# A change to a kernel

A Trainium2 kernel in raw Bass. Each change is traced through the code before it is run; then its result is given, and at the end why.

## The inputs

From the reference program:

~~~python
kernel_name = 'mk_decoder_postln_d2_seqx_r4_847a3f'
~~~

The reference program's inputs, by name, type and shape:

~~~text
x: float32 [16, 128, 512]
ctx_512: float32 [16, 128, 128]
L0_attn_wq: float32 [512, 512]
L0_attn_bq: float32 [512]
L0_attn_wk: float32 [128, 512]
L0_attn_bk: float32 [128]
L0_attn_wv: float32 [128, 512]
L0_attn_bv: float32 [128]
L0_attn_wo: float32 [512, 512]
L0_attn_bo: float32 [512]
L0_xattn_Wq: float32 [2048, 512]
L0_xattn_w_kc_q: float32 [16, 128, 384]
L0_xattn_w_kc_kv: float32 [16, 128, 128]
L0_xattn_W_qr: float32 [16, 384, 64]
L0_xattn_W_kr: float32 [16, 128, 64]
L0_xattn_Wo: float32 [512, 2048]
L0_ffn_w1: float32 [1408, 512]
L0_ffn_w2: float32 [1408, 512]
L0_ffn_w3: float32 [512, 1408]
L1_attn_Wqkv: float32 [512, 1536]
L1_attn_bqkv: float32 [1536]
L1_attn_Wout: float32 [512, 512]
L1_attn_bout: float32 [512]
L1_attn_slopes: float32 [16]
L1_xattn_Wq: float32 [512, 512]
L1_xattn_Wkv_expand: float32 [1024, 128]
L1_xattn_Wout: float32 [512, 512]
L1_ffn_gate_weight: float32 [8, 512]
L1_ffn_gate_up_weights: float32 [8, 704, 512]
L1_ffn_down_weights: float32 [8, 512, 352]
L1_ffn_shared_gate_up: float32 [1408, 512]
L1_ffn_shared_down: float32 [512, 704]
~~~

## The kernel

This version passes the check below. Parts that the changes do not touch are left out, as marked.

~~~python
import concourse.bass as bass
from concourse import mybir
from contextlib import ExitStack
F32 = mybir.dt.float32
F32R = mybir.dt.float32r
U32 = mybir.dt.uint32
ALU = mybir.AluOpType
ACT = mybir.ActivationFunctionType
AX = mybir.AxisListType.X
P = 128
B = 16
DM = 512
C = DM // P
GT = 4
G = B // GT
N = GT * P
H = 16
D = DM // H
KV = 4
XH = 16
XR = 64
XQ = 384
# ... lines 23 to 30 stand in the diff
NE = E + 2
FT = [128, 128, 96]
EPS = 1e-5
class Shared:
    pass
class Stats:
    def __init__(self, sb, i):
        self.six, self.mv = sb(f"six{i}", [P, 6]), sb(f"mv{i}", [P, 2])
        self.ve, self.rs, self.spare = sb(f"ve{i}", [P, 1]), sb(f"rs{i}", [P, 1]), sb(f"spare{i}", [P, 2])
class Transposer:
    def __init__(self, S, xth, xtl, sem):
        self.S, self.xth, self.xtl = S, xth, xtl
        self.full, self.hi, self.lo = sem("xt_full"), sem("xt_hi"), sem("xt_lo")
    def on_pe(self, pe):
        S = self.S
# ... lines 46 to 54 left out
    def on_dve(self, dve, t):
        dve.wait_ge(self.hi, t + 1)
        cols = slice(t * P, (t + 1) * P)
        dve.tensor_tensor(self.xtl[:, :, cols], four(self.S.bank[t % 2]), f32(self.xth[:, :, cols]),
                          ALU.subtract).then_inc(self.lo, 1)
class Chain:
    def __init__(self, eng, sem):
        self.eng, self.sem, self.base, self.k = eng, sem, 0, 0
# ... lines 63 to 66 left out
    def link(self, ins):
        self.eng.wait_ge(self.sem, self.mark(ins))
# ... lines 69 to 72 left out
def products(pe, out, wh, wl, xh, xl, first, last, **kw):
    pe.matmul(out, wh, xh, start=first, stop=False, **kw)
    pe.matmul(out, wh, xl, start=False, stop=False, **kw)
    return pe.matmul(out, wl, xh, start=False, stop=last, **kw)
class Phase:
    def __init__(self, nc, name):
        self.nc, self.name, self.ctx, self.sems = nc, name, ExitStack(), []
    def __enter__(self):
        return self
    def sb(self, name, shape, dt=F32):
        return self.ctx.enter_context(self.nc.sbuf_tensor(f"{self.name}_{name}", shape, dt))
    def sem(self, name):
        self.sems.append(self.ctx.enter_context(self.nc.semaphore(f"{self.name}_{name}")))
        return self.sems[-1]
# ... lines 87 to 94 left out
def four(bank):
    return bank[:, :].rearrange("p (c n) -> p c n", n=P)
def f32(ap):
    return ap.bitcast(F32)
def norm_stats(dve, ch, row, st, S):
    dve.tensor_copy(st.spare[:, 0:1], S.mhalf[:, :])
    ch.link(dve.bn_stats(out=st.six[:, :], in_=row))
    dve.tensor_copy(st.spare[:, 1:2], S.mhalf[:, :])
    ch.link(dve.bn_aggr(out=st.mv[:, :], in_=st.six[:, :]))
    return dve.tensor_scalar(st.ve[:, :], st.mv[:, 1:2], EPS, None, ALU.add)
def attention_phase(nc, S, kind, w):
# ... lines 106 to 112 left out
    with Phase(nc, kind) as phase:
        sb, sem = phase.sb, phase.sem
        xgh, xgl = sb("xgh", [P, C, N], F32R), sb("xgl", [P, C, N], F32R)
# ... lines 116 to 124 left out
        if soft:
            pr = sb("pr", [P, 2, 8, P])
            nb = sb("nb", [P, 2, 8])
            sums, rec = sb("sums", [P, 2, H]), sb("rec", [P, 2, H])
# ... lines 129 to 156 left out
        x_in = [sem(f"x_in{g}") for g in range(G)]
# ... lines 158 to 217 left out
        def tokens(b):
            return slice((b % GT) * P, (b % GT + 1) * P)
# ... lines 220 to 274 left out
            def split(p):
                src, hi, lo = pieces[p]
                n = src.shape[1] * src.shape[2]
                if kind == "gqa" and p < 2:
                    act.wait_ge(ws_rope, p + 1)
                else:
                    act.wait_ge(ws_in[p % 2], 16 * (p // 2 + 1))
                act.activation(flat(hi), ws[p % 2][:, 0:n], ACT.Copy).then_inc(ws_hi, 1)
# ... lines 283 to 367 left out
            def split(p):
                src, hi, lo = pieces[p]
                n = src.shape[1] * src.shape[2]
                if kind == "gqa" and p < 2:
                    rotate(p)
                dve.wait_ge(ws_hi, p + 1)
                dve.wait_ge(ws_in[p % 2], 16 * (p // 2 + 1))
                dve.tensor_tensor(flat(lo), ws[p % 2][:, 0:n], f32(flat(hi)), ALU.subtract).then_inc(ws_lo, 1)
# ... lines 376 to 559 left out
def latent_phase(nc, S, w):
    T = XH // 2
    GB = 2
    NG = B // GB
    NT = GB * P
    CB = DM + 3 * P + 3 * XR + P + DM
    with Phase(nc, "latent") as phase:
        sb, sem = phase.sb, phase.sem
# ... lines 568 to 574 left out
        xgh, xgl = sb("xgh", [P, C, NT], F32R), sb("xgl", [P, C, NT], F32R)
# ... lines 576 to 579 left out
        nb, sums, rec = sb("nb", [P, 8]), sb("sums", [P, 8]), sb("rec", [P, 8])
# ... lines 581 to 600 left out
        first = heads(0)[1:] + folds(0, 1) + heads(0)[:1] + folds(2) + ks(0, 0, 1, 2, 3) + folds(3) + qs(0, 0) + folds(4, 5, 6, 7) + qs(0, 1)
# ... lines 602 to 649 left out
        ys = {b: k + 1 for k, b in enumerate(e[1] for e in plan if e[0] == "y")}
# ... lines 651 to 799 left out
        def _(pe):
            for e in plan:
# ... lines 802 to 845 left out
                elif what == "S":
# ... lines 847 to 855 left out
                    for j in range(4):
                        for x in range(2):
                            rows = slice(XR * x, XR * (x + 1))
# ... lines 859 to 877 left out
                elif what in ("out0", "out1"):
# ... lines 879 to 884 left out
                    for j in range(4):
                        cols = slice(j * P, (j + 1) * P)
# ... lines 887 to 893 left out
def ternary_ffn_phase(nc, S, w):
    J = NF0
    with Phase(nc, "ternary") as phase:
        sb, sem = phase.sb, phase.sem
        xth, xtl = sb("xth", [P, C, B * P], F32R), sb("xtl", [P, C, B * P], F32R)
        RB = 3
        raw = sb("raw", [P, RB, 3, DM])
# ... lines 901 to 903 left out
        sg, hf = sb("sg", [P, 2, N]), sb("hf", [P, 2, N])
        hh, hl = sb("hh", [P, 2, N], F32R), sb("hl", [P, 2, N], F32R)
        st = [Stats(sb, i) for i in range(GT)]
        gate, up, yb = S.bank[0:2], S.bank[2:4], S.bank[4:8]
        raw_in = [sem(f"raw_in{b}") for b in range(RB)]
        summed, total, thr_done = sem("summed"), sem("total"), sem("thr_done")
        below_done, quant = sem("below_done"), sem("quant")
        gate_full, up_full, sig_done = sem("gate_full"), sem("up_full"), sem("sig_done")
        hf_done, hh_done, hl_done = sem("hf_done"), sem("hh_done"), sem("hl_done")
        down_done, y_free = sem("down_done"), sem("y_free")
# ... lines 914 to 943 left out
        def _(act):
            for t in range(B):
                xt.on_act(act, t)
            def body(g, first):
                for j in range(J + 1):
                    if j < J:
                        act.wait_ge(gate_full, g * J + (j + 1))
                        if j >= 2:
                            act.wait_ge(hf_done, g * J + (j - 1))
                        act.activation(sg[:, j % 2, :], gate[j % 2][:, :], ACT.Sigmoid).then_inc(sig_done, 1)
                    if j >= 1:
                        act.wait_ge(hf_done, g * J + j)
                        if j >= 3:
                            act.wait_ge(down_done, g * (J * GT) + (j - 2) * GT)
                        act.activation(hh[:, (j - 1) % 2, :], hf[:, (j - 1) % 2, :], ACT.Copy).then_inc(hh_done, 1)
            over_tokens(act, body)
        @block.vector
        def _(dve):
# ... lines 962 to 986 left out
            def body(g, first):
# ... lines 988 to 1018 left out
        def _(pe):
# ... lines 1020 to 1024 left out
            def body(g, first):
                toks = bass.ds(g * N, N)
                def ups(dst, m, j):
                    if first:
                        pe.wait_ge(quant, 3 * j + m + 1)
                    for c in range(C):
                        for n, x in enumerate((xth, xtl)):
                            a = pe.matmul(dst[:, :], wq[:, j, m, c * P:(c + 1) * P], x[:, c, toks],
                                          start=c == 0 and n == 0, stop=c == C - 1 and n == 1)
                    return a
                def down(j):
                    pe.wait_ge(hl_done, g * J + (j + 1))
                    if first:
                        pe.wait_ge(quant, 3 * j + 3)
                    for i in range(GT):
                        for n, h in enumerate((hh, hl)):
                            a = pe.matmul(yb[i][:, :], h[:, j % 2, i * P:(i + 1) * P], wq[:, j, 2, :],
                                          start=j == 0 and n == 0, stop=j == J - 1 and n == 1)
                        a.then_inc(down_done, 1)
                for j in range(J):
                    if j >= 2:
                        pe.wait_ge(sig_done, g * J + (j - 1))
                    ups(gate[j % 2], 0, j).then_inc(gate_full, 1)
                    if j >= 2:
                        pe.wait_ge(hf_done, g * J + (j - 1))
                    if j >= 2:
                        down(j - 2)
                    ups(up[j % 2], 1, j).then_inc(up_full, 1)
                down(J - 2)
                down(J - 1)
            over_tokens(pe, body)
        blocks.close()
def shared_ffn_phase(nc, S, w):
    WU, WD = 2 * F1 * C, len(FT) * DM
    WE = WU + WD
    J = len(FT)
# ... lines 1061 to 1067 stand in the diff
        gw = sb("gw", [P, C, E])
        gwh, gwl = (t[:, 0, 0:C * P].rearrange("p (c n) -> p c n", c=C) for t in (hh, hl))
# ... lines 1070 to 1084 stand in the diff
        diff_done, ex_done, router_chain = sem("diff_done"), sem("ex_done"), sem("router_chain")
        gate_full, up_full, sig_done = sem("gate_full"), sem("up_full"), sem("sig_done")
        hf_done, hh_done, hl_done = sem("hf_done"), sem("hh_done"), sem("hl_done")
        down_done, y_free = sem("down_done"), sem("y_free")
        blocks = ExitStack()
        block = blocks.enter_context(nc.Block())
        xt = Transposer(S, xth, xtl, sem)
# ... lines 1092 to 1095 left out
        def over_experts(eng, body):
            for s in range(2):
                body(s, s == 1)
        @block.sync
        def _(sp):
            sp.dma_start(gw[:, :, :], w["router"]).then_inc(gw_in, 16)
            sp.dma_start(route[:, :], w["route"]).then_inc(route_in, 16)
# ... lines 1103 to 1108 stand in the diff
            for t in range(B):
                for k in range(2):
                    at = bass.IndirectOffsetOnAxis(ap=S.pos[:, k * B + t:k * B + t + 1], axis=0)
# ... lines 1112 to 1123 stand in the diff
            act.wait_ge(gw_zero, 2)
            act.activation(gwh[:, :, 0:E], gw[:, :, :], ACT.Copy).then_inc(gw_hi, 1)
            for t in range(B):
                xt.on_act(act, t)
            act.wait_ge(raw_in, 16)
            act.activation(weh[:, 0, :], raw[:, :], ACT.Copy).then_inc(w_hi, 1)
# ... lines 1130 to 1139 stand in the diff
                    t = m * Q
                    for q in range(Q + 1):
                        if q >= 1:
                            act.wait_ge(hf_done, t + (2 * Q * s + q))
                            if q >= 3:
                                act.wait_ge(down_done, t * GT + GT * (2 * Q * s + q - 2))
                            b, r = (q - 1) % 2, FT[(q - 1) % J]
                            act.activation(hh[0:r, b, :], hf[0:r, b, :], ACT.Copy).then_inc(hh_done, 1)
                        if q < Q:
                            act.wait_ge(gate_full, t + (2 * Q * s + q + 1))
                            if q >= 2:
                                act.wait_ge(hf_done, t + (2 * Q * s + q - 1))
                            r = FT[q % J]
                            act.activation(sg[0:r, q % 2, :], gate[q % 2][0:r, :], ACT.Silu).then_inc(sig_done, 1)
            over_experts(act, body)
        @block.vector
        def _(dve):
            rc = Chain(dve, router_chain)
# ... lines 1158 to 1183 left out
            for dst, k in ((eq, 0), (lg, 1)):
                rc.link(dve.tensor_tensor(dst[:, :, :], io, b8(ixf[:, :, k]), ALU.is_equal))
            dve.tensor_scalar(before[:, :], S.dist[:, :], 0.0, None, ALU.is_gt)
            rc.link(dve.tensor_tensor(given[:, :, :], eq[:, :, :], lg[:, :, :], ALU.add))
            dve.tensor_copy(S.score[:, :], m8[:, :, 0:2])
            dve.tensor_reduce(count[:, :], given[:, :, :].rearrange("p t e -> p e t"), AX, ALU.add).then_inc(given_done, 1)
# ... lines 1190 to 1205 stand in the diff
            for k, own in ((0, eq), (1, lg)):
                a = dve.tensor_tensor(own[:, :, :], own[:, :, :], slot[:, :, :], ALU.mult)
            rc.link(a)
            for k, own in ((0, eq), (1, lg)):
                a = dve.tensor_reduce(posf[:, k, :], own[:, :, :], AX, ALU.add)
            rc.link(a)
            dve.tensor_copy(S.pos[:, :], posf[:, :, :].rearrange("p k t -> p (k t)")).then_inc(slots_done, 1)
            rc.link(dve.tensor_tensor(end[:, :], start[:, :], tiles[:, :], ALU.add))
# ... lines 1214 to 1222 stand in the diff
                with dve.Fori(0, G // 2) as m:
                    t = m * Q
                    def sums(gg):
                        if s == 0:
                            dve.wait_ge(scattered, m * (2 * 16 * 2 * GT) + (gg + 1) * 16 * 2 * GT)
                        for i in range(GT):
                            row = S.X[:, bass.ds(m * (2 * GT) + (gg * GT + i), 1), :].rearrange("p a n -> p (a n)")
                            dve.wait_ge(down_done, t * GT + GT * (2 * Q * s) + (gg * J * GT + (J - 1) * GT + i + 1))
                            dve.tensor_tensor(row, row, yb[i][:, :], ALU.add).then_inc(y_free, 1)
                    for q in range(Q + 1):
                        if q >= 1:
                            b, r = (q - 1) % 2, FT[(q - 1) % J]
                            dve.wait_ge(hh_done, t + (2 * Q * s + q))
                            dve.tensor_tensor(hl[0:r, b, :], hf[0:r, b, :], f32(hh[0:r, b, :]),
                                              ALU.subtract).then_inc(hl_done, 1)
# ... lines 1238 to 1251 left out
        def _(pe):
# ... lines 1253 to 1261 left out
            for g in range(G):
                if g >= 2:
                    pe.wait_ge(rt_copied, g - 1)
                cols = slice(g * N, (g + 1) * N)
# ... lines 1266 to 1279 left out
            def ups(dst, s, col, r, toks):
                for c in range(C):
                    m = products(pe, dst[0:r, :], up_w(weh, s, c, col, r), up_w(wel, s, c, col, r),
                                 xth[:, c, toks], xtl[:, c, toks], c == 0, c == C - 1)
                return m
            def body(s, last):
                with pe.Fori(0, G // 2) as m:
                    pe.wait_ge(w_lo, s + 1)
                    t = m * Q
                    def down(q):
                        j, r = q % J, FT[q % J]
                        pe.wait_ge(hl_done, t + (2 * Q * s + q + 1))
                        if j == 0 and q:
                            pe.wait_ge(y_free, m * (2 * GT) + (B * s + (q // J) * GT))
                        for i in range(GT):
                            cols = slice(i * P, (i + 1) * P)
                            ins = products(pe, yb[i][:, :], hh[0:r, q % 2, cols], hl[0:r, q % 2, cols],
                                           down_w(weh, s, j), down_w(wel, s, j), j == 0, j == J - 1)
                            ins.then_inc(down_done, 1)
                    for q in range(Q):
                        j = q % J
                        toks = bass.ds(m * (2 * N) + (q // J) * N, N)
                        if q >= 2:
                            pe.wait_ge(sig_done, t + (2 * Q * s + q - 1))
                        ups(gate[q % 2], s, j * P, FT[j], toks).then_inc(gate_full, 1)
                        if q >= 2:
                            pe.wait_ge(hf_done, t + (2 * Q * s + q - 1))
                        ups(up[q % 2], s, F1 + j * P, FT[j], toks).then_inc(up_full, 1)
                        if q >= 1:
                            down(q - 1)
                    down(Q - 1)
            over_experts(pe, body)
        blocks.close()
def expert_ffn_phase(nc, S, w):
# ... lines 1314 to 1384 stand in the diff
                pool.wait_ge(ve_done, t + 1)
                if t >= 2:
                    pool.wait_ge(x_done, t - 1)
                pool.tensor_tensor(out=st[t % 2].rs[:, :], in0=st[t % 2].ve[:, :], in1=S.mhalf[:, :],
# ... lines 1389 to 1450 stand in the diff
                               bias=shift[:, t % 2:t % 2 + 1]).then_inc(x_done, 1)
# ... lines 1452 to 1493 stand in the diff
                    dve.wait_ge(x_done, t - 1)
                dve.scalar_tensor_tensor(out=shift[:, t % 2:t % 2 + 1], in0=st[t % 2].mv[:, 0:1], scalar=-1.0,
                                         in1=st[t % 2].rs[:, :], op0=ALU.mult, op1=ALU.mult).then_inc(shift_done, 1)
# ... lines 1497 to 1506 stand in the diff
                dve.wait_ge(yg_used, 2 * t + 2)
                norm_stats(dve, ch, S.X[:, t, :], st[t % 2], S).then_inc(ve_done, 1)
# ... lines 1509 to 1563 stand in the diff
        S = Shared()
        def sb(n, shape, dt=F32):
            return ctx.enter_context(nc.sbuf_tensor(n, shape, dt))
        S.psum = ctx.enter_context(nc.psum_tensor("banks", [P, 8, N], F32))
        S.bank = [S.psum[:, i, :] for i in range(8)]
        S.X = sb("X", [P, B, DM])
# ... lines 1570 to 1585 stand in the diff
            @block.sync
            def _(sp):
                for dst, src in tables:
                    sp.dma_start(dst[:, :], src).then_inc(loaded, 16)
                sp.wait_ge(loaded, 16 * len(tables))
            @block.vector
# ... lines 1592 to 1597 left out
        if phases >= 2:
            latent_phase(nc, S, a["latent"])
        if phases >= 3:
            ternary_ffn_phase(nc, S, a["ternary"])
        if phases >= 4:
            attention_phase(nc, S, "decay", a["attn1"])
# ... lines 1604 to 1612 stand in the diff
            with nc.Block() as block:
                dbg = ctx.enter_context(nc.semaphore("dbg"))
                @block.sync
                def _(sp):
                    sp.dma_start(S.out_dram, S.X[:, :, :]).then_inc(dbg, 16)
                    sp.wait_ge(dbg, 16)
def layouts(i):
# ... lines 1620 to 1622 left out
    def rows(t):
        return np.ascontiguousarray(np.broadcast_to(t.reshape(1, -1), (P, t.size)))
    def cols(*ts):
# ... lines 1626 to 1649 left out
    up = [lay(i[f"L0_ffn_{k}"].T).reshape(P, C, NF0, P).transpose(0, 2, 1, 3).reshape(P, NF0, DM) for k in ("w1", "w2")]
    o["ternary.w"] = np.stack(up + [lay(i["L0_ffn_w3"].T)], 2)
    gu, dn = i["L1_ffn_gate_up_weights"], i["L1_ffn_down_weights"]
    sg, sd = i["L1_ffn_shared_gate_up"].reshape(2, 2, F1, DM), i["L1_ffn_shared_down"].reshape(DM, 2, F1)
# ... lines 1654 to 1662 left out
def tables():
# ... lines 1664 to 1667 left out
    def rope(pos, inv, repeat):
# ... lines 1669 to 1671 left out
        sn[:, :e.shape[1] // 2] *= -1
        return np.stack([np.cos(e), sn])
    r = rope(np.arange(H), inv, False)
    q = r.reshape(2, KV, H // KV, D).transpose(0, 2, 1, 3).reshape(2, DM)
    qk = np.concatenate([q, r[:, :KV].reshape(2, P)], 1)
    cols = np.concatenate([qk.reshape(2, 5, P), np.zeros((2, 3, P), f)], 1).transpose(2, 0, 1)
# ... lines 1678 to 1685 stand in the diff
         "kv_rope": rope(t, invk, True).transpose(1, 0, 2)}
    return {k: np.ascontiguousarray(v.astype(f)) for k, v in o.items()}
def kernel(**inputs):
    import concourse.bacc as bacc
    import numpy as np
    from concourse.bass_utils import run_bass_kernel_spmd
# ... lines 1692 to 1701 left out
~~~

## The check

Each version is built for the chip and then run in the instruction-level simulator with its race detector on. The run must end, and the outputs must be finite and agree with the reference within bounds. A version can fail by a data race, a semaphore race, a deadlock, NaN or inf, wrong values, a read of memory that it has not written, or a refusal by the build. The simulator fills memory that was never written with NaN and refuses most reads of bytes that still belong to an earlier tile.

## Change 1, to the kernel above

~~~diff
--- before.py
+++ after.py
@@ -23,8 +23,8 @@
 F0 = 1408
 NF0 = F0 // P
 E = 8
-ST = 2
-SN = ST * P
+SN = P
+MOST = B * P // SN
 TILES = (2 * B * P - E) // SN + E
 SLOTS = TILES * SN
 F1 = 352
@@ -1061,7 +1061,8 @@
     Q = 2 * J
     with Phase(nc, "shared") as phase:
         sb, sem = phase.sb, phase.sem
-        xth, xtl = sb("xth", [P, C, B * P], F32R), sb("xtl", [P, C, B * P], F32R)
+        xth = S.ring3[:, 0:C * B * P].rearrange("p (c n) -> p c n", c=C)
+        xtl = sb("xtl", [P, C, B * P], F32R)
         raw, weh, wel = S.raw, S.weh, S.wel
         sg, hf = sb("sg", [P, 2, N]), sb("hf", [P, 2, N])
         hh, hl = sb("hh", [P, 2, N], F32R), sb("hl", [P, 2, N], F32R)
@@ -1070,15 +1071,17 @@
         lg, ex, m8, eq = (sb(n, [P, B, E]) for n in ("lg", "ex", "m8", "eq"))
         ix, ixf = sb("ix", [P, B, E], U32), sb("ixf", [P, B, E])
         mx, rec = sb("mx", [P, B]), sb("rec", [P, B])
-        route = sb("route", [P, E + E * E + TILES + 1])
-        before, given = sb("before", [P, P]), sb("given", [P, B, E])
+        route = sb("route", [P, MOST + E * E + TILES])
+        scratch = sb("scratch", [P, 3, P])
+        before, past = scratch[:, 0, :], scratch[:, :, :].rearrange("p a n -> p (a n)")[:, 0:TILES * E].rearrange("p (i e) -> p i e", e=E)
+        given, slot = (scratch[:, k, :].rearrange("p (t e) -> p t e", e=E) for k in (1, 2))
         count, tiles, start, end = (sb(n, [P, E]) for n in ("count", "tiles", "start", "end"))
-        pairs, slot = sb("pairs", [P, E, E]), sb("slot", [P, B, E])
-        posf, past, owner = sb("posf", [P, 2, B]), sb("past", [P, TILES, E]), sb("owner", [P, TILES])
+        pairs = sb("pairs", [P, E, MOST])
+        posf, owner = sb("posf", [P, 2, B]), sb("owner", [P, TILES])
+        turns = sb("turns", [P, 2, TILES])
         gate, up, yb = S.bank[0:2], S.bank[2:4], S.bank[4:8]
         raw_in, w_hi, w_lo = sem("raw_in"), sem("w_hi"), sem("w_lo")
         route_in, given_done, ranked = sem("route_in"), sem("given_done"), sem("ranked")
-        tile_in = sem("tile_in")
         slots_done, rows_done, scattered = sem("slots_done"), sem("rows_done"), sem("scattered")
         gw_in, gw_zero, gw_hi, gw_lo = sem("gw_in"), sem("gw_zero"), sem("gw_hi"), sem("gw_lo")
         rt_full, rt_copied, lg_full = sem("rt_full"), sem("rt_copied"), sem("lg_full")
@@ -1103,6 +1106,8 @@
             sp.dma_start(raw[:, :], w["experts"][E * P:(E + 1) * P, :]).then_inc(raw_in, 16)
             sp.wait_ge(w_lo, 1)
             sp.dma_start(raw[:, :], w["experts"][(E + 1) * P:(E + 2) * P, :]).then_inc(raw_in, 16)
+            sp.wait_ge(w_lo, 2)
+            sp.dma_start(raw[:, :], w["experts"][0:P, :]).then_inc(raw_in, 16)
         @block.gpsimd
         def _(pool):
             pool.wait_ge(slots_done, 1)
@@ -1112,12 +1117,6 @@
                     pool.indirect_dma_start(S.x_slots, at, S.X[:, t, :], None).then_inc(scattered, 16)
                 if t % GT == GT - 1:
                     pool.wait_ge(scattered, 16 * 2 * (t + 1))
-            pool.wait_ge(rows_done, 1)
-            for i in range(2):
-                pool.wait_ge(w_lo, i + 2)
-                rows = bass.IndirectOffsetOnAxis(ap=S.weight_rows[:, i:i + 1], axis=0)
-                pool.indirect_dma_start(raw[:, :], None, w["experts"], rows).then_inc(tile_in, 16)
-                pool.wait_ge(tile_in, 16 * (i + 1))
         @block.scalar
         def _(act):
             act.wait_ge(gw_in, 16)
@@ -1130,10 +1129,7 @@
             act.wait_ge(diff_done, 1)
             act.activation(ex[:, :, :], lg[:, :, :], ACT.Exp).then_inc(ex_done, 1)
             def body(s, last):
-                if s == 0:
-                    act.wait_ge(raw_in, 32)
-                else:
-                    act.wait_ge(tile_in, 16)
+                act.wait_ge(raw_in, 32 + 16 * s)
                 act.wait_ge(gate_full, 2 * Q * s + 1)
                 act.activation(weh[:, 1 - s, :], raw[:, :], ACT.Copy).then_inc(w_hi, 1)
                 with act.Fori(0, G // 2) as m:
@@ -1190,16 +1186,15 @@
             dve.wait_ge(w_hi, 1)
             dve.tensor_tensor(wel[:, 0, :], raw[:, :], f32(weh[:, 0, :]), ALU.subtract).then_inc(w_lo, 1)
             dve.wait_ge(route_in, 16)
-            steps = route[:, 0:E].unsqueeze(1).broadcast_to((P, E, E))
-            earlier = route[:, E:E + E * E].rearrange("p (a b) -> p a b", b=E)
-            tile_ids = route[:, E + E * E:E + E * E + TILES]
-            e8 = lambda t: t[:, :].unsqueeze(2).broadcast_to((P, E, E))
+            steps = route[:, 0:MOST].unsqueeze(1).broadcast_to((P, E, MOST))
+            earlier = route[:, MOST:MOST + E * E].rearrange("p (a b) -> p a b", b=E)
+            tile_ids = route[:, MOST + E * E:MOST + E * E + TILES]
             dve.wait_ge(ranked, 1)
             rc.link(dve.tensor_copy(end[:, :], yb[1][:, 0:E]))
-            rc.link(dve.tensor_tensor(pairs[:, :, :], e8(end), steps, ALU.is_gt))
+            rc.link(dve.tensor_tensor(pairs[:, :, :], end[:, :].unsqueeze(2).broadcast_to((P, E, MOST)), steps, ALU.is_gt))
             rc.link(dve.tensor_reduce(tiles[:, :], pairs[:, :, :], AX, ALU.add))
-            rc.link(dve.tensor_tensor(pairs[:, :, :], earlier, tiles[:, :].unsqueeze(1).broadcast_to((P, E, E)), ALU.mult))
-            rc.link(dve.tensor_reduce(start[:, :], pairs[:, :, :], AX, ALU.add))
+            rc.link(dve.tensor_tensor(pairs[:, :, 0:E], earlier, tiles[:, :].unsqueeze(1).broadcast_to((P, E, E)), ALU.mult))
+            rc.link(dve.tensor_reduce(start[:, :], pairs[:, :, 0:E], AX, ALU.add))
             rc.link(dve.scalar_tensor_tensor(out=slot[:, :, :], in0=start[:, :].unsqueeze(1).broadcast_to((P, B, E)),
                                              scalar=float(SN), in1=yb[0][:, 0:B * E].rearrange("p (t e) -> p t e", e=E),
                                              op0=ALU.mult, op1=ALU.add))
@@ -1214,9 +1209,15 @@
             rc.link(dve.tensor_tensor(past[:, :, :], tile_ids.unsqueeze(2).broadcast_to((P, TILES, E)),
                                       end[:, :].unsqueeze(1).broadcast_to((P, TILES, E)), ALU.is_ge))
             rc.link(dve.tensor_reduce(owner[:, :], past[:, :, :], AX, ALU.add))
-            rc.link(dve.tensor_scalar(owner[:, :], owner[:, :], E - 1.0, float(P), ALU.min, ALU.mult))
-            p_id = route[:, E + E * E + TILES:E + E * E + TILES + 1]
-            dve.tensor_scalar(S.weight_rows[:, :], owner[:, :], p_id, None, ALU.add).then_inc(rows_done, 1)
+            rc.link(dve.tensor_scalar(owner[:, :], owner[:, :], E - 1.0, None, ALU.min))
+            for k in range(2):
+                a = dve.tensor_scalar(turns[:, k, :], owner[:, :], 3.0 * k + 3.0, -3.0, ALU.is_ge, ALU.mult)
+            rc.link(a)
+            rc.link(dve.tensor_tensor(turns[:, 0, :], turns[:, 0, :], turns[:, 1, :], ALU.add))
+            dve.tensor_tensor(S.ring[:, :], owner[:, :], turns[:, 0, :], ALU.add).then_inc(rows_done, 1)
+            dve.tensor_scalar(S.owner1[:, :], owner[:, :], 1.0, None, ALU.add).then_inc(rows_done, 1)
+            dve.tensor_scalar(S.free_at[:, :], end[:, :], 1.0, None, ALU.add).then_inc(rows_done, 1)
+            dve.wait_ge(rows_done, 3)
             def body(s, last):
                 dve.wait_ge(w_hi, s + 2)
                 dve.tensor_tensor(wel[:, 1 - s, :], raw[:, :], f32(weh[:, 1 - s, :]), ALU.subtract).then_inc(w_lo, 1)
@@ -1314,71 +1315,82 @@
     WU, WD = 2 * F1 * C, len(FT) * DM
     WE = WU + WD
     J = len(FT)
-    PIECES = [slice(0, WU // 2), slice(WU // 2, WU), slice(WU, WE)]
-    NP = len(PIECES)
-    GB = 4
+    HW = J * P
+    PIECES = [slice(i * WE // 3, (i + 1) * WE // 3) for i in range(3)]
+    NX = 4
     with Phase(nc, "expert") as phase:
         sb, sem = phase.sb, phase.sem
-        raw = [sb("raw", [P, WE]), S.raw]
+        raw = [S.raw, sb("raw", [P, WE])]
         weh, wel = S.weh, S.wel
-        xin = sb("xin", [P, 2, ST * DM])
-        xgh, xgl = sb("xgh", [P, 2, C, SN], F32R), sb("xgl", [P, 2, C, SN], F32R)
-        sg, hf = sb("sg", [P, 2, SN]), sb("hf", [P, 2, SN])
-        hh, hl = sb("hh", [P, 2, SN], F32R), sb("hl", [P, 2, SN], F32R)
-        ys = sb("ys", [P, 2, ST, DM])
-        yg = sb("yg", [P, GB, DM])
+        xin = sb("xin", [P, NX, DM])
+        yg = xin
+        xgh, xgl = sb("xgh", [P, 2, C, P], F32R), sb("xgl", [P, 2, C, P], F32R)
+        sg, hf = sb("sg", [P, 2, F1]), sb("hf", [P, 2, F1])
+        hth, htl = sb("hth", [P, 2, HW], F32R), sb("htl", [P, 2, HW], F32R)
+        ys = sb("ys", [P, 2, DM])
         st = [Stats(sb, i) for i in range(2)]
-        shift = sb("shift", [P, 2])
-        gate, up, yb, tr = S.bank[0:2], S.bank[2:4], S.bank[4:6], S.bank[6:8]
+        shift, spare = sb("shift", [P, 2]), sb("spare", [P, 4])
+        gate, up, yb, tr, ht = S.bank[0:2], S.bank[2:4], S.bank[4:6], S.bank[6], S.bank[7]
+        first_in = [sem(f"first_in{b}") for b in range(2)]
         raw_in = [sem(f"raw_in{b}") for b in range(2)]
-        x_in = [sem(f"x_in{b}") for b in range(2)]
+        x_in = [sem(f"x_in{b}") for b in range(NX)]
         y_out = [sem(f"y_out{b}") for b in range(2)]
-        yg_in = [sem(f"yg_in{b}") for b in range(GB)]
-        w_hi, w_lo = sem("w_hi"), sem("w_lo")
+        yg_in = [sem(f"yg_in{b}") for b in range(NX)]
+        w_hi, w_ready, tile_done, spare_set = sem("w_hi"), sem("w_ready"), sem("tile_done"), sem("spare_set")
         tr_full, tr_hi, tr_lo = sem("tr_full"), sem("tr_hi"), sem("tr_lo")
-        gate_full, up_full, sig_done = sem("gate_full"), sem("up_full"), sem("sig_done")
-        hf_done, hh_done, hl_done = sem("hf_done"), sem("hh_done"), sem("hl_done")
-        down_done, y_copied, yg_used = sem("down_done"), sem("y_copied"), sem("yg_used")
+        gate_full, up_full, sig_done, hf_done = sem("gate_full"), sem("up_full"), sem("sig_done"), sem("hf_done")
+        ht_full, ht_hi, ht_lo = sem("ht_full"), sem("ht_hi"), sem("ht_lo")
+        y_copied, yg_used = sem("y_copied"), sem("yg_used")
         ve_done, rs_done, dve_chain = sem("ve_done"), sem("rs_done"), sem("dve_chain")
         shift_done, x_done, stored = sem("shift_done"), sem("x_done"), sem("stored")
-        def over_tiles(eng, body):
-            assert TILES % 2 == 1
-            for i in range(3):
-                body(i, i % 2, i == 0, False)
-            with eng.Fori(0, (TILES - 5) // 2) as n:
-                for s in range(2):
-                    body(n * 2 + (s + 3), (s + 3) % 2, False, False)
-            body(TILES - 2, 1, False, False)
-            body(TILES - 1, 0, False, True)
-        def at_rows(t, i):
-            v = t.rearrange("(i a p) n -> i p a n", a=ST, p=P)
-            return v[i] if isinstance(i, int) else v[bass.ds(i, 1)].rearrange("o p a n -> (o p) a n")
+        def rows(t, i):
+            return t[i * P:(i + 1) * P, :]
         blocks = ExitStack()
         block = blocks.enter_context(nc.Block())
         @block.sync
         def _(sp):
-            def load(i, b):
-                sp.dma_start(xin[:, b, :].rearrange("p (a n) -> p a n", a=ST), at_rows(S.x_slots, i)).then_inc(x_in[b], 16)
-            load(0, 0)
-            load(1, 1)
-            def body(i, b, first, last):
-                if not last and not (isinstance(i, int) and i == TILES - 2):
-                    sp.wait_ge(tr_full, i * ST + ST)
-                    load(i + 2, b)
-                sp.wait_ge(y_copied, i * ST + ST)
-                sp.dma_start(at_rows(S.y_slots, i), ys[:, b, :, :]).then_inc(y_out[b], 16)
-            over_tiles(sp, body)
-            with sp.Fori(0, G) as g:
+            def load(i):
+                sp.dma_start(xin[:, i % NX, :], rows(S.x_slots, i)).then_inc(x_in[i % NX], 16)
+            for i in range(NX):
+                load(i)
+            for e in (1, 2):
+                sp.dma_start(raw[e % 2][:, :], w["experts"][e * P:(e + 1) * P, :]).then_inc(first_in[e % 2], 16)
+            for i in range(TILES):
+                if i + NX < TILES:
+                    sp.wait_ge(tr_full, i + 1)
+                    load(i + NX)
+                sp.wait_ge(y_copied, i + 1)
+                sp.dma_start(rows(S.y_slots, i), ys[:, i % 2, :]).then_inc(y_out[i % 2], 16)
+            for g in range(G):
                 sp.wait_ge(x_done, g * GT + GT)
-                sp.dma_start(S.out_dram[:, bass.ds(g * GT, GT), :], S.X[:, bass.ds(g * GT, GT), :]).then_inc(stored, 16)
+                sp.dma_start(S.out_dram[:, g * GT:(g + 1) * GT, :], S.X[:, g * GT:(g + 1) * GT, :]).then_inc(stored, 16)
             sp.wait_ge(stored, 16 * G)
         @block.gpsimd
         def _(pool):
-            for i in range(2, TILES):
-                if i >= 3:
-                    pool.wait_ge(w_lo, (i - 2) * NP)
-                rows = bass.IndirectOffsetOnAxis(ap=S.weight_rows[:, i:i + 1], axis=0)
-                pool.indirect_dma_start(raw[i % 2][:, :], None, w["experts"], rows).then_inc(raw_in[i % 2], 16)
+            pool.memset(spare[:, 1:2], 0.0).then_inc(w_ready, 1)
+            pool.memset(spare[:, 2:3], 0.0).then_inc(tile_done, 1)
+            pool.memset(spare[:, 0:1], 0.0).then_inc(spare_set, 1)
+            pool.wait_ge(spare_set, 1)
+            for e in range(1, E):
+                b = e % 2
+                if e >= 3:
+                    free = pool.value_load(S.free_at[0:1, e - 3:e - 2], min_val=1, max_val=TILES + 1)
+                    pool.wait_ge(tile_done, free)
+                    pool.tensor_tensor(out=spare[:, 3:4], in0=spare[:, 0:1], in1=spare[:, 0:1], op=ALU.add)
+                if e < 3:
+                    pool.wait_ge(first_in[b], 16)
+                else:
+                    pool.wait_ge(raw_in[b], 16 * ((e - 1) // 2))
+                for p in range(3):
+                    pool.tensor_copy(weh[:, e % 3, PIECES[p]], raw[b][:, PIECES[p]]).then_inc(w_hi, 1)
+                for p in range(3):
+                    pool.wait_ge(w_hi, 3 * (e - 1) + p + 1)
+                    a = pool.tensor_tensor(out=wel[:, e % 3, PIECES[p]], in0=raw[b][:, PIECES[p]],
+                                           in1=f32(weh[:, e % 3, PIECES[p]]), op=ALU.subtract)
+                a.then_inc(w_ready, 1)
+                if e + 2 < E:
+                    pool.wait_ge(w_ready, e + 1)
+                    pool.dma_start(raw[b][:, :], w["experts"][(e + 2) * P:(e + 3) * P, :]).then_inc(raw_in[b], 16)
             for b in range(2):
                 pool.wait_ge(y_out[b], 16 * ((TILES + 1 - b) // 2))
             def norm(t):
@@ -1389,62 +1401,41 @@
                                    op=ALU.pow).then_inc(rs_done, 1)
             for n in range(2 * B):
                 t, k = n // 2, n % 2
-                if n >= GB:
-                    pool.wait_ge(yg_used, n - GB + 1)
+                if n >= NX:
+                    pool.wait_ge(yg_used, n - NX + 1)
                 at = bass.IndirectOffsetOnAxis(ap=S.pos[:, k * B + t:k * B + t + 1], axis=0)
-                pool.indirect_dma_start(yg[:, n % GB, :], None, S.y_slots, at).then_inc(yg_in[n % GB], 16)
-                if k == 1 and n >= GB:
+                pool.indirect_dma_start(yg[:, n % NX, :], None, S.y_slots, at).then_inc(yg_in[n % NX], 16)
+                if k == 1 and n >= NX:
                     norm(t - 2)
             norm(B - 2)
             norm(B - 1)
         @block.scalar
         def _(act):
-            def split(i, b, p):
-                if p == 0 and not (isinstance(i, int) and i == 1):
-                    act.wait_ge(raw_in[b], i * 8 + (-8 if b else 0))
-                act.activation(weh[:, b, PIECES[p]], raw[b][:, PIECES[p]], ACT.Copy).then_inc(w_hi, 1)
-            def tokens(i, b):
-                for a in range(ST):
-                    act.wait_ge(tr_full, i * ST + (a + 1))
-                    act.activation(xgh[:, b, :, a * P:(a + 1) * P], four(tr[a]), ACT.Copy).then_inc(tr_hi, 1)
-            def sums(i, b, fills):
-                for a in range(ST):
-                    act.wait_ge(down_done, i * (J * ST) + ((J - 1) * ST + a + 1))
-                    if a == 0 and fills is not None:
-                        act.wait_ge(y_out[b], fills)
-                    act.activation(ys[:, b, a, :], yb[a][:, :], ACT.Copy).then_inc(y_copied, 1)
-            tokens(0, 0)
-            def body(i, b, first, last):
-                for j in range(J):
-                    q = (b + j) % 2
-                    if not first or j >= 1:
-                        hidden(i, j - 1, 1 - q, first)
-                    if not first and j == 1:
-                        early = isinstance(i, int) and i < 3
-                        sums(i + -1, 1 - b, None if early else i * 8 + (-8 if b else -16))
-                    act.wait_ge(gate_full, i * J + (j + 1))
-                    if not first or j >= 2:
-                        act.wait_ge(hf_done, i * J + (j - 1))
-                    r = FT[j]
-                    act.activation(sg[0:r, q, :], gate[q][0:r, 0:SN], ACT.Silu).then_inc(sig_done, 1)
-                    if not last and j == 0:
-                        tokens(i + 1, 1 - b)
-                    if not last and j == 1:
-                        if not first:
-                            act.wait_ge(down_done, i * (J * ST))
-                        split(i + 1, 1 - b, 0)
-                        split(i + 1, 1 - b, 1)
-                    if not last and j == 2:
-                        split(i + 1, 1 - b, 2)
-            def hidden(i, j, q, first):
-                act.wait_ge(hf_done, i * J + (j + 1))
-                if not first or j >= 2:
-                    act.wait_ge(down_done, i * (J * ST) + (j - 1) * ST)
-                r = FT[j % J]
-                act.activation(hh[0:r, q, :], hf[0:r, q, :], ACT.Copy).then_inc(hh_done, 1)
-            over_tiles(act, body)
-            hidden(TILES - 1, J - 1, (J - 1) % 2, False)
-            sums(TILES - 1, 0, 16 * (TILES // 2))
+            def tokens(i):
+                act.wait_ge(tr_full, i + 1)
+                if i >= 2:
+                    act.wait_ge(up_full, i - 1)
+                act.activation(xgh[:, i % 2, :, :], four(tr), ACT.Copy).then_inc(tr_hi, 1)
+            def store(i):
+                act.wait_ge(tile_done, i + 2)
+                if i >= 2:
+                    act.wait_ge(y_out[i % 2], 16 * (i // 2))
+                act.activation(ys[:, i % 2, :], yb[i % 2], ACT.Copy).then_inc(y_copied, 1)
+            tokens(0)
+            for i in range(TILES):
+                act.wait_ge(gate_full, i + 1)
+                if i >= 2:
+                    act.wait_ge(hf_done, i - 1)
+                act.activation(sg[:, i % 2, :], gate[i % 2][:, 0:F1], ACT.Silu).then_inc(sig_done, 1)
+                if i + 1 < TILES:
+                    tokens(i + 1)
+                if i >= 1:
+                    store(i - 1)
+                act.wait_ge(ht_full, i + 1)
+                if i >= 2:
+                    act.wait_ge(tile_done, i)
+                act.activation(hth[:, i % 2, :], ht[:, 0:HW], ACT.Copy).then_inc(ht_hi, 1)
+            store(TILES - 1)
             for t in range(B):
                 act.wait_ge(shift_done, t + 1)
                 act.activation(S.X[:, t, :], S.X[:, t, :], ACT.Identity, scale=st[t % 2].rs[:, :],
@@ -1452,42 +1443,24 @@
         @block.vector
         def _(dve):
             ch = Chain(dve, dve_chain)
-            def split(i, b, p):
-                dve.wait_ge(w_hi, i * NP + (p + 1 - NP))
-                dve.tensor_tensor(wel[:, b, PIECES[p]], raw[b][:, PIECES[p]], f32(weh[:, b, PIECES[p]]),
-                                  ALU.subtract).then_inc(w_lo, 1)
-            def tokens(i, b):
-                for a in range(ST):
-                    dve.wait_ge(tr_hi, i * ST + (a + 1))
-                    cols = slice(a * P, (a + 1) * P)
-                    dve.tensor_tensor(xgl[:, b, :, cols], four(tr[a]), f32(xgh[:, b, :, cols]),
-                                      ALU.subtract).then_inc(tr_lo, 1)
-            def hidden(i, j, q):
-                r = FT[j % J]
-                dve.wait_ge(hh_done, i * J + (j + 1))
-                dve.tensor_tensor(hl[0:r, q, :], hf[0:r, q, :], f32(hh[0:r, q, :]), ALU.subtract).then_inc(hl_done, 1)
-            tokens(0, 0)
-            def body(i, b, first, last):
-                for j in range(J):
-                    q = (b + j) % 2
-                    r = FT[j]
-                    if not first or j >= 1:
-                        hidden(i, j - 1, 1 - q)
-                    dve.wait_ge(sig_done, i * J + (j + 1))
-                    dve.wait_ge(up_full, i * J + (j + 1))
-                    if not first or j >= 2:
-                        dve.wait_ge(hh_done, i * J + (j - 1))
-                    dve.tensor_tensor(hf[0:r, q, :], sg[0:r, q, :], up[q][0:r, 0:SN], ALU.mult).then_inc(hf_done, 1)
-                    if not last:
-                        if j == 0:
-                            tokens(i + 1, 1 - b)
-                        if j == 1:
-                            split(i + 1, 1 - b, 0)
-                            split(i + 1, 1 - b, 1)
-                        if j == 2:
-                            split(i + 1, 1 - b, 2)
-            over_tiles(dve, body)
-            hidden(TILES - 1, J - 1, (J - 1) % 2)
+            def tokens(i):
+                dve.wait_ge(tr_hi, i + 1)
+                if i >= 2:
+                    dve.wait_ge(up_full, i - 1)
+                dve.tensor_tensor(xgl[:, i % 2, :, :], four(tr), f32(xgh[:, i % 2, :, :]), ALU.subtract).then_inc(tr_lo, 1)
+            tokens(0)
+            for i in range(TILES):
+                dve.wait_ge(sig_done, i + 1)
+                dve.wait_ge(up_full, i + 1)
+                if i >= 2:
+                    dve.wait_ge(ht_full, i - 1)
+                dve.tensor_tensor(hf[:, i % 2, :], sg[:, i % 2, :], up[i % 2][:, 0:F1], ALU.mult).then_inc(hf_done, 1)
+                if i + 1 < TILES:
+                    tokens(i + 1)
+                dve.wait_ge(ht_hi, i + 1)
+                if i >= 2:
+                    dve.wait_ge(tile_done, i)
+                dve.tensor_tensor(htl[:, i % 2, :], ht[:, 0:HW], f32(hth[:, i % 2, :]), ALU.subtract).then_inc(ht_lo, 1)
             def shifts(t):
                 dve.wait_ge(rs_done, t + 1)
                 if t >= 2:
@@ -1497,10 +1470,10 @@
             for t in range(B):
                 for k in range(2):
                     n = 2 * t + k
-                    dve.wait_ge(yg_in[n % GB], 16 * (n // GB + 1))
+                    dve.wait_ge(yg_in[n % NX], 16 * (n // NX + 1))
                     if k:
                         dve.wait_ge(yg_used, n)
-                    dve.scalar_tensor_tensor(out=S.X[:, t, :], in0=yg[:, n % GB, :], scalar=S.score[:, 2 * t + k:2 * t + k + 1],
+                    dve.scalar_tensor_tensor(out=S.X[:, t, :], in0=yg[:, n % NX, :], scalar=S.score[:, 2 * t + k:2 * t + k + 1],
                                              in1=S.X[:, t, :], op0=ALU.mult, op1=ALU.add).then_inc(yg_used, 1)
                 if t >= 1:
                     shifts(t - 1)
@@ -1509,55 +1482,59 @@
             shifts(B - 1)
         @block.tensor
         def _(pe):
-            def transposes(i, b, first):
-                pe.wait_ge(x_in[b], i * 8 + (8 if b else 16))
-                for a in range(ST):
-                    if not first:
-                        pe.wait_ge(tr_lo, i * ST + (a - ST + 1))
-                    for c in range(C):
-                        m = pe.transpose(tr[a][:, c * P:(c + 1) * P], xin[:, b, a * DM + c * P:a * DM + (c + 1) * P],
-                                         S.ident[:, :])
-                    m.then_inc(tr_full, 1)
-            def ups(dst, b, col, r):
+            def owner(i):
+                ring = pe.value_load(S.ring[0:1, i:i + 1], min_val=0, max_val=2)
+                order = pe.value_load(S.owner1[0:1, i:i + 1], min_val=1, max_val=E)
+                return ring, order
+            def transposes(i):
+                pe.wait_ge(x_in[i % NX], 16 * (i // NX + 1))
+                if i:
+                    pe.wait_ge(tr_lo, i)
                 for c in range(C):
-                    at = slice(c * 2 * F1 + col, c * 2 * F1 + col + r)
-                    m = products(pe, dst[0:r, 0:SN], weh[:, b, at], wel[:, b, at], xgh[:, b, c, :], xgl[:, b, c, :],
-                                 c == 0, c == C - 1)
+                    m = pe.transpose(tr[:, c * P:(c + 1) * P], xin[:, i % NX, c * P:(c + 1) * P], S.ident[:, :])
+                m.then_inc(tr_full, 1)
+            def moving(t, ring, lo, n, r=P):
+                return t[0:r, bass.ds(ring, 1), lo:lo + n].rearrange("p a n -> p (a n)")
+            def ups(dst, i, ring, col):
+                for c in range(C):
+                    at = c * 2 * F1 + col
+                    m = products(pe, dst[:, 0:F1], xgh[:, i % 2, c, :], xgl[:, i % 2, c, :],
+                                 moving(weh, ring, at, F1), moving(wel, ring, at, F1), c == 0, c == C - 1)
                 return m
-            def down(i, j, q, b, first):
-                pe.wait_ge(hl_done, i * J + (j + 1))
-                if j == 0 and not first:
-                    pe.wait_ge(y_copied, i * ST)
-                r = FT[j]
-                for a in range(ST):
-                    cols = slice(a * P, (a + 1) * P)
-                    at = slice(WU + j * DM, WU + (j + 1) * DM)
-                    products(pe, yb[a][:, :], hh[0:r, q, cols], hl[0:r, q, cols], weh[0:r, b, at], wel[0:r, b, at],
-                             j == 0, j == J - 1).then_inc(down_done, 1)
-            transposes(0, 0, True)
-            def body(i, b, first, last):
+            def down(i, ring):
+                pe.wait_ge(ht_lo, i + 1)
+                if i >= 2:
+                    pe.wait_ge(y_copied, i - 1)
                 for j in range(J):
-                    q = (b + j) % 2
-                    if j == 0:
-                        pe.wait_ge(tr_lo, i * ST + ST)
-                        if not first:
-                            pe.wait_ge(w_lo, i * NP + (2 - NP))
-                    if not first or j >= 2:
-                        pe.wait_ge(sig_done, i * J + (j - 1))
-                    ups(gate[q], b, j * P, FT[j]).then_inc(gate_full, 1)
-                    if not first or j >= 2:
-                        pe.wait_ge(hf_done, i * J + (j - 1))
-                    ups(up[q], b, F1 + j * P, FT[j]).then_inc(up_full, 1)
-                    if j == 0 and not first:
-                        down(i + -1, J - 1, 1 - q, 1 - b, False)
-                    if j == 1 and not first:
-                        pe.wait_ge(w_lo, i * NP)
-                    if j >= 1:
-                        down(i, j - 1, 1 - q, b, first)
-                    if j == 0 and not last:
-                        transposes(i + 1, 1 - b, False)
-            over_tiles(pe, body)
-            down(TILES - 1, J - 1, (J - 1) % 2, 0, False)
+                    r, cols = FT[j], slice(j * P, (j + 1) * P)
+                    m = products(pe, yb[i % 2], hth[0:r, i % 2, cols], htl[0:r, i % 2, cols],
+                                 moving(weh, ring, WU + j * DM, DM, r), moving(wel, ring, WU + j * DM, DM, r),
+                                 j == 0, j == J - 1)
+                m.then_inc(tile_done, 1)
+            transposes(0)
+            rings = [owner(0)]
+            for i in range(TILES):
+                ring, order = rings[i]
+                pe.wait_ge(w_ready, order)
+                pe.wait_ge(tr_lo, i + 1)
+                if i >= 2:
+                    pe.wait_ge(sig_done, i - 1)
+                ups(gate[i % 2], i, ring, 0).then_inc(gate_full, 1)
+                if i >= 2:
+                    pe.wait_ge(hf_done, i - 1)
+                ups(up[i % 2], i, ring, F1).then_inc(up_full, 1)
+                if i + 1 < TILES:
+                    rings.append(owner(i + 1))
+                    transposes(i + 1)
+                if i >= 1:
+                    down(i - 1, rings[i - 1][0])
+                pe.wait_ge(hf_done, i + 1)
+                if i >= 1:
+                    pe.wait_ge(ht_lo, i)
+                for j in range(J):
+                    m = pe.transpose(ht[0:FT[j], j * P:(j + 1) * P], hf[:, i % 2, j * P:j * P + FT[j]], S.ident[:, :])
+                m.then_inc(ht_full, 1)
+            down(TILES - 1, rings[TILES - 1][0])
         blocks.close()
 def build(nc, a, out, phases=6):
     with ExitStack() as ctx:
@@ -1570,16 +1547,18 @@
         S.ident, S.ones_f = sb("ident", [P, P]), sb("ones_f", [P, P])
         S.mhalf, S.iota = sb("mhalf", [P, 1]), sb("iota", [P, E])
         S.tern_part = sb("tern_part", [P, 3 * G])
-        S.tril, S.upper, S.causal = sb("tril", [P, P]), sb("upper", [P, P]), sb("causal", [P, P])
         S.dist = sb("dist", [P, P])
         S.x_dram = a[""]["x"].rearrange("b p n -> p b n")
         S.ctx_dram = a[""]["ctx"].rearrange("b p n -> p b n")
         S.out_dram = out.rearrange("b p n -> p b n")
         S.x_slots, S.y_slots = (nc.dram_tensor(n, (SLOTS, DM), F32).ap() for n in ("x_slots", "y_slots"))
-        S.pos, S.weight_rows = sb("pos", [P, 2 * B], U32), sb("weight_rows", [P, TILES], U32)
+        S.pos, S.free_at = sb("pos", [P, 2 * B], U32), sb("free_at", [P, E], U32)
+        S.ring, S.owner1 = sb("ring", [P, TILES], U32), sb("owner1", [P, TILES], U32)
         S.score = sb("score", [P, 2 * B])
         S.ternary = a["ternary"]["w"]
         S.rope_rows, S.rope_cols, S.kv_rope = a[""]["rope_rows"], a[""]["rope_cols"], a[""]["kv_rope"]
+        masks = ctx.enter_context(ExitStack())
+        S.tril, S.upper, S.causal = (masks.enter_context(nc.sbuf_tensor(n, [P, P], F32)) for n in ("tril", "upper", "causal"))
         loaded, S.ones_set = ctx.enter_context(nc.semaphore("tables_in")), ctx.enter_context(nc.semaphore("ones_set"))
         tables = [(S.ident, a[""]["ident"]), (S.tril, a[""]["tril"]), (S.upper, a[""]["upper"]), (S.causal, a[""]["causal"]), (S.dist, a[""]["dist"]), (S.iota, a[""]["iota"])]
         with nc.Block() as block:
@@ -1604,9 +1583,12 @@
         if phases >= 5:
             attention_phase(nc, S, "causal", a["cross1"])
         if phases >= 6:
+            masks.close()
             WE = 2 * F1 * C + len(FT) * DM
             S.raw = sb("weights_raw", [P, WE])
-            S.weh, S.wel = sb("weh", [P, 2, WE], F32R), sb("wel", [P, 2, WE], F32R)
+            weights = sb("weights", [P, 3, 2, WE], F32R)
+            S.weh, S.wel = weights[:, :, 0, :], weights[:, :, 1, :]
+            S.ring3 = weights[:, 2, :, :].rearrange("p h n -> p (h n)")
             shared_ffn_phase(nc, S, a["expert"])
             expert_ffn_phase(nc, S, a["expert"])
         else:
@@ -1678,8 +1660,7 @@
     invk = (1.0 / f(10000.0) ** (np.arange(0, P, 2, dtype=f) / f(P))).astype(f)
     d = t[:, None] - t[None, :]
     earlier = np.arange(E)[:, None] > np.arange(E)[None, :]
-    route = np.concatenate([np.arange(E) * SN, earlier.reshape(-1), np.arange(TILES)])
-    route = np.concatenate([np.tile(route, (P, 1)), t[:, None]], 1)
+    route = np.tile(np.concatenate([np.arange(MOST) * SN, earlier.reshape(-1), np.arange(TILES)]), (P, 1))
     o = {"expert.route": route, "ident": np.eye(P), "tril": np.where(d >= 0, 1.0, 0.0), "upper": np.where(d <= 0, 1.0, 0.0),
          "causal": np.where(d >= 0, 0.0, -1e38), "dist": np.maximum(-d, 0), "iota": np.tile(np.arange(E), (P, 1)),
          "rope_rows": np.broadcast_to(qk, (P, 2, DM + P)), "rope_cols": cols,
~~~

### Trace

1. Inventory, in diff order.
 - Constants: SN=128, MOST=16, TILES=(4096-8)//128+8=39.
 - Shared phase buffers: `xth` moves into `S.ring3`; `before`, `given`, `slot` and `past` share `scratch`; `pairs` and `route` change width; `turns` is new.
 - Shared sync and gpsimd: a third load of `raw` (expert 0) replaces two indirect loads and `tile_in`. The scalar body waits on `raw_in`.
 - Shared vector: new tile counting, `S.ring`, `S.owner1`, `S.free_at`, `rows_done` to 3.
 - Expert phase: rewritten with tokens stationary, weights moving, a three-slot ring, Pool splitting, `ht` in bank 7 and `tr` in bank 6.
 - build: the masks are freed before the weights; `weights` is [P,3,2,WE]. tables: new `route`.

2. Can `raw` be overwritten early in the shared phase? Loads raise `raw_in` to 16, 32 and 48. Load two waits `w_lo` 1 and load three waits `w_lo` 2, which follows `w_hi` 2 and `raw_in` 32. Scalar waits 32+16*s, giving 32 and 48. Body s=1 writes `weh[:, 0]` after `gate_full` 2Q+1, the first gate of body 1. By the Trainium skill (TensorE), matmuls complete in program order, so every body 0 read of slot 0 is over. Slot 0 ends holding expert 0. Nothing is lost with `tile_in`.

3. Does `xth` in the ring collide? WE=2816+1536=4352. Slot 2 has 8704 columns and `xth` takes 8192. This phase writes only slots 0 and 1, so slot 2 is free until the expert block.

4. `scratch` has 384 columns: before 0:128, given 128:256, slot 256:384, past 0:312. `past` is written after `ranked` and after the linked multiplies that read `slot`. `given` and `before` feed the rank stage, whose exact PE lines are left out; the vector stream waits for `ranked` before it writes `slot` or `past`. The `count` reduce comes earlier in the vector stream.

5. Counts: `pairs` compares each count with 0,128,...,1920, so tiles=ceil(count/128), at most 16 because a token picks an expert at most once. `pairs[:, :, 0:E]` then gives the starts. Owner 7 gives turns -3-3, hence ring 1; owner 3 gives 0; owner 5 gives 2. All equal owner%3. The reads of `owner` and `turns` are linked. The three final writes reach `rows_done` 3 before the block ends. Route has 16+64+39=119 columns on both sides.

6. Space in the shared phase, bytes per partition. Base: X 32768, ident and ones 1024, mhalf and iota 36, tern_part 48, dist 512, pos and free_at 160, ring and owner1 312, score 128, total 34988. raw 17408 and weights 104448 give 156844. Phase: xtl 32768; sg, hf, hh, hl 16384; gw 128; lg, ex, m8, eq 2048; ix, ixf 1024; mx, rec 128; route 476; scratch 1536; the four small tensors 128; pairs 512; posf and owner 284; turns 312, total 55728. The sum is 212572, against about 212,800. Rounding to 32 bytes adds about 68, still below. The expert phase adds about 49.8 KB to the base, near 206.7 KB. Both fit, the first narrowly.

7. Expert weights, raw buffers. `first_in` covers e=1 and 2. For e=3,4,5,6,7 Pool waits 16,16,32,32,48; loads e+2 raise `raw_in[1]` for 3,5,7 and `raw_in[0]` for 4,6. Each load waits `w_ready` e+1, after expert e's last subtraction. Each subtraction waits for its copy through `w_hi`, 3(e-1)+p+1, as the skill's GPSIMD page asks of dependent Pool instructions where cores differ.

8. Ring reuse. e=3 writes slot 0 after `tile_done` reaches end[0]+1. The memset gives 1 and tile i brings i+2, so expert 0's last tile gives exactly end[0]+1. PE waits `w_ready` owner+1: the memset is expert 0's, expert 1 brings 2. The slots agree.

9. Can `tile_done`'s two producers satisfy a wait in different ways? `store(0)` waits 2: memset plus tile 0, or tiles 0 and 1. Tile 1's down needs `ht_lo` 2, hence `ht_hi` 2, which Scalar issues after `store(0)`. So tile 1 cannot stand in for the memset. In general tile i+1 follows `store(i)`. The vector wait at i=2 for value 2 has the same guard.

10. Deadlock? PE issues ups(i), with its `w_ready` wait, before down(i-1). If tile i-1 were the last of expert e-3 and tile i belonged to e, Pool and PE would block each other. That takes two empty experts in a row. From owner 0 to 1, `w_ready` 2 needs no tile. With 4096 assignments over 8 experts, printed lines give no sign of empties; the drawn router is not printed. For populated experts the handoff advances.

11. PSUM and SBUF: for the double buffers, at i=0,1 no reuse wait is needed. At i=2: gate waits `sig_done` 1, up waits `hf_done` 1, down(2) waits `y_copied` 1, xgh and xgl wait `up_full` 1, hf waits `ht_full` 1, hth and htl wait `tile_done` 2, meaning tile 0. At i=38 the same formulas give 37, 37, 37, 37, 37, and 38. Bank 6 is rewritten after `tr_lo`, bank 7 after `ht_lo` i; both follow the Scalar reads.

12. Unwritten reads in `ht`? The third transpose writes 96 rows, yet Scalar and Vector read 128. Bank 7 was `yb[3]` in the shared phase, fully written by `down`. The extra rows of hth are never used, since down takes `0:r`. F1=352, and 256:352 is the last hf slice.

13. Each token is its own row in the outputs, a padding row of `x_slots` too: hth is stationary with tokens as columns, so a padding row affects only its own y row, never gathered. The transposes move data and do not sum it.

14. xin and yg share memory. x_in for tile 4 waits 32, and load i+4 waits `tr_full` i+1. The gathers begin after `y_out` 320 and 304, which follow all 39 tiles.

15. Legality: gate uses 352 columns and yb 512, within a bank; Pool touches SBUF only. The ring slice has a single middle element, so flattening describes one run. Whether Pool's copy to F32R rounds like Scalar's, the Trainium skill does not say; this stays a residual risk.

16. The forecast is a pass. The riskiest access is Pool overwriting a ring slot that PE reads; `pool.wait_ge(tile_done, free)` with end+1 closes it. The remaining doubts are the narrow margin in space, empty experts and F32R rounding.

Verdict before the run: it passes the check (chance of passing: 76 in 100).

### Result

The version passed the check. It also gave the right result on a Trainium2 chip.

## Why change 1 passed

A near version failed with a semaphore race:

~~~text
SemaphoreRace: PE (I-18408) increments semaphore 154:expert_tile_done from 1 to 2 and is not ordered after Pool (I-16601)'s wait for it >= 1, which can be met by Pool (I-16599) (incremented it to 1) and also by this update: on hardware the wait may pass after either.
~~~

From that version to this one:

~~~diff
--- before.py
+++ after.py
@@ -1330,5 +1330,5 @@
         ys = sb("ys", [P, 2, DM])
         st = [Stats(sb, i) for i in range(2)]
-        shift, spare = sb("shift", [P, 2]), sb("spare", [P, 2])
+        shift, spare = sb("shift", [P, 2]), sb("spare", [P, 4])
         gate, up, yb, tr, ht = S.bank[0:2], S.bank[2:4], S.bank[4:6], S.bank[6], S.bank[7]
         first_in = [sem(f"first_in{b}") for b in range(2)]
@@ -1337,5 +1337,5 @@
         y_out = [sem(f"y_out{b}") for b in range(2)]
         yg_in = [sem(f"yg_in{b}") for b in range(NX)]
-        w_hi, w_ready, tile_done = sem("w_hi"), sem("w_ready"), sem("tile_done")
+        w_hi, w_ready, tile_done, spare_set = sem("w_hi"), sem("w_ready"), sem("tile_done"), sem("spare_set")
         tr_full, tr_hi, tr_lo = sem("tr_full"), sem("tr_hi"), sem("tr_lo")
         gate_full, up_full, sig_done, hf_done = sem("gate_full"), sem("up_full"), sem("sig_done"), sem("hf_done")
@@ -1369,6 +1369,7 @@
         def _(pool):
             pool.memset(spare[:, 1:2], 0.0).then_inc(w_ready, 1)
-            pool.memset(spare[:, 0:1], 0.0).then_inc(tile_done, 1)
-            pool.wait_ge(tile_done, 1)
+            pool.memset(spare[:, 2:3], 0.0).then_inc(tile_done, 1)
+            pool.memset(spare[:, 0:1], 0.0).then_inc(spare_set, 1)
+            pool.wait_ge(spare_set, 1)
             for e in range(1, E):
                 b = e % 2
@@ -1376,5 +1377,5 @@
                     free = pool.value_load(S.free_at[0:1, e - 3:e - 2], min_val=1, max_val=TILES + 1)
                     pool.wait_ge(tile_done, free)
-                    pool.tensor_tensor(out=spare[:, 1:2], in0=spare[:, 0:1], in1=spare[:, 0:1], op=ALU.add)
+                    pool.tensor_tensor(out=spare[:, 3:4], in0=spare[:, 0:1], in1=spare[:, 0:1], op=ALU.add)
                 if e < 3:
                     pool.wait_ge(first_in[b], 16)
~~~

The riskiest place is `tile_done`, which has two producers: one Pool memset and PE's `m.then_inc(tile_done, 1)`. The near version used `pool.wait_ge(tile_done, 1)` to wait for its own memset. PE's first increment is ordered neither after that wait nor after the memset's increment, and by the message it could meet the threshold in the memset's place.

The passing version waits for `spare[:, 0:1]` through `spare_set`. Only that column's memset increments it. The `tile_done` memset now writes column 2 and has no wait for value 1 in the printed static code.

The lowest static threshold left is 2, in `store(0)` and in the `i == 2` waits before `hth` and `htl`. Those two come after `store(1)`, which has already waited for 3: Scalar's in program order, Vector's through `ht_hi` 3. In `store(0)`, `act.wait_ge(tile_done, i + 2)` means memset plus tile 0. Tile 1 cannot stand in, since its down waits `ht_lo` 2, which needs `ht_hi` 2, issued by Scalar after `store(0)`. The same chain holds for each later tile. So `pool.wait_ge(tile_done, free)`, with end+1, means that the expert's last tile has been read, where `free` is at least 2.

The rule, that a wait must not be satisfiable by one increment and also, in its place, by another that is not ordered after the wait, comes from the message.

The trace in hindsight. The forecast was right. Steps 8 and 9 decided it: slot reuse at end+1, and tile 1 held behind `store(0)`. Step 9 tested Scalar's and Vector's waits but not Pool's own. With an empty expert 0, `free` would be 1, but tile 0 would then wait for `w_ready` 2 or more, which Pool raises after the `tile_done` memset, so PE's first increment would be ordered after the increment that the wait counts (not run). Step 10 left empties open, since the drawn router is not printed; the pass settles it for these inputs only. Step 6 recounts to 212572 against about 212,800, about 200 left after its 68 of rounding; the build settles that fit. Step 13's claim that transposes "do not sum" sits beside the skill's `in.T @ identity`; the simulator and chip passes settle these inputs. Step 15's F32R doubt is settled the same way, and step 4 rested on left-out rank lines.

To carry over. When one semaphore gets a start increment from one engine and running increments from another, check every wait, lowest threshold first, for whether the second engine's increment can stand in for the start one. Include thresholds loaded at run time at their smallest value.
